# A change to a kernel

A Trainium2 kernel in raw Bass. Each change is traced through the code before it is run; then its result is given, and at the end why.

## The inputs

The reference program's inputs, by name, type and shape:

~~~text
x: float32 [4, 512, 128]
ctx_1024: float32 [4, 154, 128]
L0_attn_W_in: float32 [576, 128]
L0_attn_dw_weight: float32 [256, 4]
L0_attn_dw_bias: float32 [256]
L0_attn_W_bc: float32 [4096, 256]
L0_attn_W_out: float32 [128, 256]
L0_attn_skip: float32 [256]
L0_attn_A_log: float32 [32, 32]
L0_attn_dt_bias: float32 [32]
L0_xattn_Wq: float32 [128, 128]
L0_xattn_bq: float32 [128]
L0_xattn_Wk: float32 [128, 128]
L0_xattn_bk: float32 [128]
L0_xattn_Wv: float32 [128, 128]
L0_xattn_bv: float32 [128]
L0_ffn_gate_w: float32 [15, 128]
L0_ffn_fc1_w: float32 [15, 256, 128]
L0_ffn_fc1_b: float32 [15, 256]
L0_ffn_geglu_mult: float32 [15, 128]
L0_ffn_fc2_w: float32 [15, 128, 128]
L0_ffn_fc2_b: float32 [15, 128]
L0_ffn_s_fc1_w: float32 [512, 128]
L0_ffn_s_fc1_b: float32 [512]
L0_ffn_s_geglu_mult: float32 [256]
L0_ffn_s_fc2_w: float32 [128, 256]
L0_ffn_s_fc2_b: float32 [128]
~~~

## The kernel

This version passes the check below. Parts that the changes do not touch are left out, as marked.

~~~python
import concourse.bass as bass
from concourse import mybir
from contextlib import ExitStack
B, T, D = 4, 512, 128
DI, H, NS, DH, KW = 256, 32, 32, 8, 4
L = 32
NC = T // L
HG = 4
G = H // HG
UG = 4
U = G // UG
UT = UG * T
TT = T // 128
CT = 128 // L
S = 154
# ... lines 16 to 22 left out
BZ, BX, CZ, CX = range(4)
ORDER = [E, E + 1] + list(range(E))
AHEAD = ((UG,), (UG + 1,), (UG + 2, UG + 3), ())
HEAD = [("val", 0), ("val", 1), ("dt",), ("kd",), ("ut", 0), ("ut", 1)]
# ... lines 27 to 29 left out
REC_STEPS = 3 + 4 * (L - 1)
# ... lines 31 to 34 left out
MAIN_STEPS = 10
# ... lines 36 to 48 left out
def ring_orders():
    act = [("dtb", g) for g in range(UG)]
    dve = [("c", g) for g in range(UG)]
    for u in range(U):
        act += [("bc", u * UG + s, c) for s in range(u, UG) for c in range(4)]
        dve += [("dtn", 2 * u)] + [("rn", u * UG, c) for c in (BX, CZ, CX, BZ)]
        act += [("ub", u, c) for c in range(CT)]
        for s in range(UG):
# ... lines 57 to 60 left out
            if s + 1 < UG:
                dve += [("rn", g + 1, c) for c in (BX, CZ, CX, BZ)]
# ... lines 63 to 71 left out
def build(nc, xT, x, ctxT, WinT, Wbc, WoutT, skip, A_log, dtb, cw, cb, Wq, bq, Wk, bk, Wv, bv,
# ... lines 73 to 78 left out
    AX = mybir.AxisListType.X
    ctx = ExitStack()
    with ctx:
# ... lines 82 to 96 left out
        causal_sb = sb("causal_sb", 128, L)
        chunk_sb = sb("chunk_sb", 128, T)
        own_sb = sb("own_sb", 128, HG + 1)
# ... lines 100 to 113 left out
        NT = sb("NT", 128, 4, G * T)
        coef = sb("coef", 128, 2, G * T)
        dt_rep = sb("dt_rep", 128, G * T)
        winv = sb("winv", 128, G * T)
# ... lines 118 to 120 left out
        u_tok = sb("u_tok", 128, TT, DI)
        prod = sb("prod", 128, 2, 2, T)
        nag = sb("nag", 128, 2, T)
        dt_parts = sb("dt_parts", 128, T, dtype=bf16)
        c_parts = sb("c_parts", 128, T, dtype=bf16)
        rn = sb("rn", 128, T)
        rn_parts = sb("rn_parts", 128, 2, T, dtype=bf16)
        dX = sb("dX", 128, NC, 2, UG, DH)
        ctx_sb = sb("ctx_sb", 128, S)
        phi = sb("phi", 128, 4, G * NC)
        xres = sb("xres", 128, TT, D)
        stats = sb("stats", 128, TT, 6)
        mv = sb("mv", 128, TT, 2)
        rstd = sb("rstd", 128, TT)
# ... lines 135 to 143 stand in the diff
        v_pad = NT[:, 3, 0:2 * (T + 3)].rearrange("p (h t) -> p h t", h=2)
        log_p = NT[:, 3, 3 * T:4 * T]
        rest = NT[:, 3, UT:UT + T]
# ... lines 147 to 152 stand in the diff
            return coef[:, 0, g * T:(g + 1) * T].rearrange("p (t c m) -> p t c m", t=TT, c=CT)
        def kT(u):
            return coef[:, 1, u * UT:(u + 1) * UT].rearrange("p (s c t k) -> p s c t k", s=2, c=2, t=TT)
        wide = raw_sb[:, :, :, :].rearrange("p s c t -> p (s c t)")
        su = wide[:, 0:1024].rearrange("p (t i) -> p t i", t=TT)
        sg = wide[:, 1024:2048].rearrange("p (t i) -> p t i", t=TT)
        yf = wide[:, 2048:3072].rearrange("p (t i) -> p t i", t=TT)
        yfT = wide[:, 3072:4096].rearrange("p (j k t) -> p j k t", j=2, k=2)
        def raw(g):
            u, s = divmod(g, UG)
            if s < 2:
                return raw_sb[:, s]
            if u == 0:
                return NT[:, s, UT:2 * UT].rearrange("p (c t) -> p c t", c=4)
            return coef[:, s - 2, 0:UT].rearrange("p (c t) -> p c t", c=4)
        NTf = NT[:, :, :].rearrange("p a t -> p (a t)")
# ... lines 169 to 174 left out
        coeff = coef[:, :, :].rearrange("p a t -> p (a t)")
# ... lines 176 to 216 left out
        v_free = sig("v_free")
        pads = sig("pads")
        pad_zeros = sig("pad_zeros")
# ... lines 220 to 226 left out
        rec_steps = sig("rec_steps")
        sums_done = sig("sums_done")
        inv_done = sig("inv_done")
# ... lines 230 to 232 left out
        pool_main = sig("pool_main")
        main_steps = sig("main_steps")
        phi_done = sig("phi_done")
        um_done = sig("um_done")
        dx_psum = sig("dx_psum")
# ... lines 238 to 242 left out
        y_done = sig("y_done")
# ... lines 244 to 283 left out
        v_at = {k: i for i, k in enumerate(dve_ring)}
        def a_bank(key):
            return P[a_at[key] % 2]
        def v_bank(key):
            return P[2 + v_at[key] % 2]
        def grp(g):
            return slice(g * T, (g + 1) * T)
        def layer_norm(dve, steps, root, src, dst):
            if made(steps):
                dve.wait_ge(steps, made(steps))
            for t in range(TT):
                dve.bn_stats(stats[:, t, :], src[:, t, :]).then_inc(steps, one(steps))
            dve.wait_ge(steps, made(steps))
            for t in range(TT):
                dve.bn_aggr(mv[:, t, :], stats[:, t, :]).then_inc(steps, one(steps))
            dve.wait_ge(root, 1)
            dve.reciprocal(rstd[:, :], rstd[:, :]).then_inc(steps, one(steps))
            dve.wait_ge(steps, made(steps))
            for t in range(TT):
                dve.tensor_scalar(dst[:, t, :], src[:, t, :], mv[:, t, 0:1], rstd[:, t:t + 1],
                                           ALU.subtract, ALU.mult).then_inc(steps, one(steps))
        def split(dve, steps, parts, value, residue):
            dve.wait_ge(steps, made(steps))
            dve.tensor_copy(parts, value).then_inc(steps, one(steps))
            dve.wait_ge(steps, made(steps))
            dve.tensor_tensor(residue, value, parts, ALU.subtract).then_inc(steps, one(steps))
            dve.wait_ge(steps, made(steps))
            dve.tensor_copy(parts[64:128], residue[64:128]).then_inc(steps, one(steps))
            dve.wait_ge(steps, made(steps))
            dve.tensor_tensor(parts[96:128], residue[96:128], parts[96:128],
                              ALU.subtract).then_inc(steps, one(steps))
# ... lines 315 to 333 left out
        def head_drain(act, at, i):
# ... lines 335 to 340 left out
            else:
                act.activation(v_pad[:, i, 3:3 + T], P[k % 2][:, :], ACT.Copy).then_inc(a_free, 1)
# ... lines 343 to 346 left out
        def head_u(act, at, j):
            k = at[("ut", j)]
            act.wait_ge(a_full, k + 1)
            act.activation(u_tok[:, 2 * j:2 * j + 2, :].rearrange("p t i -> p (t i)"), P[k % 2][:, :],
                           ACT.Copy).then_inc(a_free, 1)
        def head_conv(dve, at, k):
            if k == 0:
                dve.wait_ge(a_free, at[("val", 1)] + 1)
                dve.wait_ge(pad_zeros, 1)
            for h in range(2):
                if made(conv_steps) > 1:
                    dve.wait_ge(conv_steps, made(conv_steps) - 1)
                if k == 0:
                    ins = dve.tensor_scalar(conv[:, h, :], v_pad[:, h, 0:T], cw_sb[:, h, 0:1],
                                            cb_sb[:, h:h + 1], ALU.mult, ALU.add)
                else:
                    ins = dve.scalar_tensor_tensor(
                        out=conv[:, h, :], in0=v_pad[:, h, k:k + T], scalar=cw_sb[:, h, k:k + 1],
                        in1=conv[:, h, :], op0=ALU.mult, op1=ALU.add)
                ins.then_inc(conv_steps, one(conv_steps))
        def head_dt_start(dve, at):
# ... lines 368 to 370 left out
            dve.tensor_scalar(log_p, exp_dt, -1.0 / LOG_TERMS * (-1) ** LOG_TERMS, None,
                                          ALU.mult).then_inc(dt_steps, one(dt_steps))
        def head_log(dve, k):
            dve.wait_ge(dt_steps, made(dt_steps))
            dve.scalar_tensor_tensor(
                out=log_p, in0=log_p, scalar=(1.0 if k % 2 else -1.0) / k, in1=exp_dt,
                op0=ALU.add, op1=ALU.mult).then_inc(dt_steps, one(dt_steps))
# ... lines 378 to 382 left out
        def head_c_parts(dve, at):
            dve.wait_ge(a_free, at[("kd",)] + 1)
            dve.scalar_tensor_tensor(out=log_p, in0=sig_k, scalar=K_MAX, in1=exp_dt,
                                     op0=ALU.mult, op1=ALU.mult).then_inc(dt_steps, one(dt_steps))
# ... lines 387 to 390 left out
        CONSTS = [(onehot_sb, onehot), (tiled_sb, tiled_eye), (causal_sb, causal),
                  (chunk_sb, chunk_on), (own_sb, own_head), (gw_sb, gwT), (bv_sb, bv)]
        a_in = prodf[:, 0:G]
# ... lines 394 to 397 left out
        first = {key: i for i, key in enumerate(HEAD)}
        with nc.Block() as block:
# ... lines 400 to 420 left out
            def _(pool):
                pool.memset(v_pad[:, :, 0:3], 0.0).then_inc(pad_zeros, 1)
                pool.memset(ones_sb[:, :], 1.0).then_inc(prep_pool, 1)
            @block.tensor
            def _(pe):
                for i in range(4):
                    head_product(pe, first, i, loads=6)
                for j in range(2):
                    head_transposes(pe, first, j)
            @block.vector
            def _(dve):
                for k in range(KW):
                    head_conv(dve, first, k)
                head_dt_start(dve, first)
# ... lines 435 to 437 left out
                head_c_parts(dve, first)
# ... lines 439 to 444 left out
                dve.tensor_scalar(neg_a[:, :], neg_a[:, :], -1.0, None, ALU.mult).then_inc(prep_dve, 1)
            @block.scalar
            def _(act):
                for i in range(4):
                    head_drain(act, first, i)
                head_silu(act)
                for j in range(2):
                    head_u(act, first, j)
# ... lines 453 to 456 left out
        with nc.Fori(0, B) as b:
            with nc.Block() as block:
                @block.sync
                def _(sp):
# ... lines 461 to 470 left out
                    sp.wait_ge(y_done, NC)
# ... lines 472 to 474 left out
                def _(pe):
# ... lines 476 to 480 left out
                    def ring_v(key, weights, moving):
                        k = v_at[key]
                        if k >= 2:
                            pe.wait_ge(v_free, k - 1)
# ... lines 485 to 497 left out
                    def norm_sum(u, n):
                        s, c = divmod(n, 4)
                        off = 124 - (c * 8 + s % 2 * HG)
                        pe.wait_ge(sq_done, 4 * UG * u + n + 1)
                        if u and n == 0:
                            pe.wait_ge(dx_done, 2 * HG * UG * u)
                        pe.matmul(P[4 + n // 8][:, :], onehot_sb[:, off:off + 128], sq[:, n % 2, :],
                                  start=(n % 8 == 0), stop=(n % 8 == 7)).then_inc(norm_acc, 1)
                    def u_blocks(u):
                        for c in range(CT):
                            k = a_at[("ub", u, c)]
                            pe.wait_ge(a_free, k - 1)
                            pe.matmul(P[k % 2][:, :].rearrange("p (t m) -> p t m", t=TT),
                                      tiled_sb[32 * c:32 * c + 32, :],
                                      u_tok[32 * c:32 * c + 32, :, u * 128:u * 128 + 128],
                                      start=True, stop=True).then_inc(a_full, 1)
                    def rn_cast(g):
                        pe.wait_ge(rn_steps, RN_STEPS * (g // 2 + 1))
                        for c in (BX, CZ, CX, BZ):
                            pick = (g % 2 * 4 + c) * 128
                            ring_v(("rn", g, c), rn_pick_sb[:, pick:pick + 128],
                                   rn_parts[:, g // 2 % 2, :])
                    def dt_rows_of(p):
                        ring_v(("dtn", p), dt_rows_sb[:, p * 128:p * 128 + 128], dt_parts[:, :])
                    def kt(g):
                        pe.wait_ge(main_steps, MAIN_STEPS * (g + 1))
                        for j in range(2):
                            o = a_bank(("kt", g, j))
                            pe.wait_ge(a_free, a_at[("kt", g, j)] - 1)
                            for t in range(TT):
                                last = pe.transpose(
                                    o[:, t * 128:t * 128 + 128],
                                    NT[:, 2 + j, g * T + t * 128:g * T + t * 128 + 128], eye_sb[:, :])
                            last.then_inc(a_full, 1)
                    def attend(g):
                        o = v_bank(("g", g))
                        pe.wait_ge(v_free, v_at[("g", g)] - 1)
                        for ch in range(NC):
                            s = slice(g * T + ch * L, g * T + ch * L + L)
                            for j in range(2):
                                for h in range(HG):
                                    r = slice(32 * h, 32 * h + 32)
                                    last = pe.matmul(o[r, ch * L:ch * L + L], NT[r, 2 + j, s], NT[r, j, s],
                                                     start=(j == 0), stop=(j == 1))
                        last.then_inc(v_full, 1)
                    def chunk_inputs(g):
                        pe.wait_ge(a_free, a_at[("kt", g, 1)] + 1)
                        pe.wait_ge(um_done, g + 1)
                        if g % UG == 0:
                            pe.wait_ge(norm_root, 2 * (g // UG + 1))
                        else:
                            pe.wait_ge(dx_done, 2 * HG * g)
                        for j in range(2):
                            for t in range(TT):
                                last = pe.matmul(P[4 + j][:, t * 128:t * 128 + 128],
                                                 kT(g // UG)[:, g % 2, j, t, :],
                                                 um(g)[:, t, :, :].rearrange("p c m -> p (c m)"),
                                                 start=True, stop=True)
                            last.then_inc(dx_psum, 1)
                    def outputs(u, ch):
                        t, c = divmod(ch, CT)
                        o = P[6 + t // 2]
                        if ch == 0:
                            pe.wait_ge(v_free, v_at[("g", u * UG + UG - 1)] + 1)
                        elif u == 0:
                            pe.wait_ge(xbd_done, HG * ch)
                        else:
                            pe.wait_ge(xbd_last, ch)
                        for m in range(UG):
                            g = u * UG + m
                            col = (t % 2) * DI + g * 32
                            oo = o[32 * c:32 * c + 32, col:col + 32]
                            s = slice(g * T + ch * L, g * T + ch * L + L)
                            last = pe.matmul(oo, gm[:, s], u_bd(u)[:, c, t, m * 32:m * 32 + 32],
                                             start=True, stop=(ch == 0))
                            if ch:
# ... lines 574 to 580 stand in the diff
                        k = a_at[("gate", j)]
                        pe.wait_ge(x_loaded, 32)
                        pe.wait_ge(a_free, k - 1)
                        for t in (2 * j, 2 * j + 1):
                            last = pe.matmul(P[k % 2][:, (t % 2) * DI:(t % 2 + 1) * DI],
                                             x_in[:, t * 128:t * 128 + 128], win_sb[:, 0:DI],
                                             start=True, stop=True)
                        last.then_inc(a_full, 1)
                    for u in range(U):
                        for n in range(4 * UG):
                            if u == 0:
                                bc(n // 4, n % 4)
                            elif n < 4 * (UG - 1):
                                bc(UG + 1 + n // 4, n % 4)
                            if n >= 1:
                                norm_sum(u, n - 1)
                            if u:
# ... lines 598 to 604 stand in the diff
                            g = u * UG + s
                            kt(g)
                            if s == 1:
                                chunk_inputs(g)
                                if u == 0:
                                    bc(UG, 2)
                            if s + 1 < UG:
                                rn_cast(g + 1)
                            if s != 1:
                                chunk_inputs(g)
                            if s == 2 and u == 0:
                                bc(UG, 3)
                            for k in AHEAD[s] if u == 0 else ():
                                ring_a(("dtb", k), heads_sb[:, k * 128:k * 128 + 128], dt_parts[:, :])
# ... lines 619 to 630 left out
                    def keys():
                        pe.wait_ge(dx_done, 2 * HG * G)
# ... lines 633 to 650 left out
                    def mix(j):
                        pe.wait_ge(yft_done, j + 1)
                        pe.wait_ge(v_free, len(dve_ring))
# ... lines 654 to 671 left out
                    for ch in range(8, 12):
                        outputs(U - 1, ch)
# ... lines 674 to 685 left out
                def _(act):
# ... lines 687 to 689 left out
                    def drain_dt(g):
                        act.wait_ge(a_full, a_at[("dtb", g)] + 1)
                        act.activation(coef[:, 0, grp(g)], a_bank(("dtb", g))[:, :], ACT.Copy,
                                       scale=neg_a[:, g:g + 1]).then_inc(na_done, 1)
                        act.activation(dt_rep[:, grp(g)], a_bank(("dtb", g))[:, :],
# ... lines 695 to 702 left out
                    def drain_bc(g, c):
                        act.wait_ge(a_full, a_at[("bc", g, c)] + 1)
                        if g == UG:
                            act.wait_ge(main_steps, MAIN_STEPS)
                        if g < UG:
                            squares(g, c, a_bank(("bc", g, c))[:, :])
                        act.activation(raw(g)[:, c, :], a_bank(("bc", g, c))[:, :],
                                       ACT.Copy).then_inc(a_free, 1)
                    def drain_gate(j):
                        act.wait_ge(a_full, a_at[("gate", j)] + 1)
                        act.wait_ge(main_steps, MAIN_STEPS * (UG + 1))
                        act.activation(sg[:, 2 * j:2 * j + 2, :].rearrange("p t i -> p (t i)"),
                                       a_bank(("gate", j))[:, :], ACT.Silu).then_inc(a_free, 1)
                    def drain_dx(g):
                        for j in range(2):
                            act.wait_ge(dx_psum, 2 * g + j + 1)
                            if g == UG:
                                act.wait_ge(state_steps, STATE_STEPS * (NC - 1))
                            for h in range(HG):
                                r = slice(32 * h, 32 * h + 32)
                                act.activation(
                                    dX[r, :, j, g % UG, :],
                                    P[4 + j][r, :].rearrange("p (n h d) -> p n h d", h=HG, d=DH)[:, :, h, :],
                                    ACT.Copy).then_inc(dx_done, 1)
                    def spread(ch):
                        act.wait_ge(state_steps, STATE_STEPS * ch)
                        if ch >= 2:
# ... lines 730 to 737 stand in the diff
                            act.wait_ge(sums_done, g + 1)
                            act.activation(winv[:, grp(g)], winv[:, grp(g)], ACT.Exp,
                                           scale=-1.0).then_inc(inv_done, 1)
                    def own_blocks(u):
                        for c in range(CT):
                            act.wait_ge(a_full, a_at[("ub", u, c)] + 1)
                            for h in range(HG):
                                act.activation(
                                    u_bd(u)[:, c].rearrange("p t (m h d) -> p (t m) h d", h=HG, d=DH)[:, :, h, :],
                                    a_bank(("ub", u, c))[:, :].rearrange(
                                        "p (m h d) -> p m h d", h=HG, d=DH)[:, :, h, :],
                                    ACT.Copy, scale=own_sb[:, h:h + 1]).then_inc(a_free if h == HG - 1 else ub_part, 1)
                    def norm_roots(p):
                        act.wait_ge(norm_acc, 8 * (p + 1))
                        if p:
                            act.wait_ge(rn_steps, RN_STEPS * p)
                        act.activation(rn[:, :], P[4 + p % 2][:, :], ACT.Sqrt).then_inc(norm_root, 1)
                    def logs(u):
                        for g in range(u * UG, (u + 1) * UG):
                            act.wait_ge(w_steps, 2 * (g + 1))
                            act.activation(winv[:, grp(g)], winv[:, grp(g)], ACT.Ln).then_inc(lnw_done, 1)
                    for u in range(U):
                        if u:
                            act.wait_ge(main_steps, MAIN_STEPS * UG)
                            act.wait_ge(dx_psum, 2 * UG)
                        for n in range(4 * UG):
                            if u == 0:
                                drain_bc(n // 4, n % 4)
                            else:
# ... lines 767 to 769 left out
                                squares(UG + n // 4, n % 4, raw(UG + n // 4)[:, n % 4, :])
# ... lines 771 to 776 left out
                            if u and n + 1 < NC:
                                spread(n + 1)
                        norm_roots(2 * u + 1)
                        act.wait_ge(rec_steps, REC_STEPS * (u + 1))
                        own_blocks(u)
                        for g in range(u * UG, (u + 1) * UG):
                            if g % UG >= 2:
                                act.wait_ge(dx_psum, 2 * (g - 1))
# ... lines 785 to 790 left out
                            for k in AHEAD[g] if u == 0 else ():
                                drain_dt(k)
                                drain(("c", k), coef[:, 1, grp(k)], a_bank(("c", k))[:, :], ACT.Copy)
# ... lines 794 to 821 left out
                    act.activation(rstd[:, :], mv[:, :, 1], ACT.Sqrt, bias=eps_sb[:, :]).then_inc(ln_root, 1)
                @block.gpsimd
                def _(pool):
                    pool.memset(NT[:, ZZ, 0:UT:L], 1.0).then_inc(pads, 1)
                    pool.memset(NT[:, ZZ, UT::L], 1.0).then_inc(pads, 1)
                    def find_w(g):
                        pool.wait_ge(a_free, a_at[("dtb", g)] + 1)
                        pool.wait_ge(na_done, g + 1)
                        pool.tensor_tensor(winv[:, grp(g)], dt_rep[:, grp(g)], coef[:, 0, grp(g)],
                                           ALU.mult).then_inc(w_steps, 1)
                        if g < UG:
                            pool.wait_ge(v_free, v_at[("c", g)] + 1)
                        else:
                            pool.wait_ge(a_free, a_at[("c", g)] + 1)
# ... lines 836 to 841 stand in the diff
                            "p (a j) (g c) -> p a j g c", a=2, g=UG)
# ... lines 843 to 861 stand in the diff
                            if ch >= 2 and u == 0:
# ... lines 863 to 900 stand in the diff
                            find_w((u + 2) * UG - 1)
                        states(u)
                @block.vector
                def _(dve):
                    def drain_c(g):
                        dve.wait_ge(v_full, v_at[("c", g)] + 1)
                        dve.tensor_copy(coef[:, 1, grp(g)], v_bank(("c", g))[:, :]).then_inc(v_free, one(v_free))
                    for g in range(UG):
                        drain_c(g)
                    def products(u):
                        lo, hi, M = u * UT, (u + 1) * UT, UG * NC
                        if u == 0:
                            dve.wait_ge(a_free, a_at[("dtb", UG - 1)] + 1)
                            dve.wait_ge(na_done, UG)
                            dve.wait_ge(v_free, made(v_free))
                            dve.wait_ge(pads, 2)
                        else:
                            dve.wait_ge(a_free, a_at[("c", G - 1)] + 1)
                            dve.wait_ge(na_done, G)
                            dve.wait_ge(main_steps, made(main_steps))
                        dve.tensor_copy(NT[:, ZS, lo:hi:L], coef[:, 0, lo:hi:L]).then_inc(rec_steps, one(rec_steps))
                        dve.tensor_copy(NT[:, SZ, lo:hi:L], dt_rep[:, lo:hi:L]).then_inc(rec_steps, one(rec_steps))
                        dve.tensor_copy(NT[:, SS, lo:hi:L], coef[:, 1, lo:hi:L]).then_inc(rec_steps, one(rec_steps))
                        for t in range(1, L):
                            dve.wait_ge(rec_steps, made(rec_steps) - (1 if t > 1 else 0))
                            dve.tensor_tensor(
                                step_b[:, t % 2], NT[:, 0:2, lo + t - 1:hi:L],
                                dt_rep[:, lo + t:hi:L].unsqueeze(1).to_broadcast([128, 2, M]),
                                ALU.mult).then_inc(rec_steps, one(rec_steps))
                            dve.wait_ge(rec_steps, made(rec_steps) - 1)
                            dve.tensor_tensor(
                                step_a,
                                NT[:, 2:4, lo + t - 1:hi:L].unsqueeze(1).to_broadcast([128, 2, 2, M]),
                                coef[:, :, lo + t:hi:L].unsqueeze(2).to_broadcast([128, 2, 2, M]),
                                ALU.mult).then_inc(rec_steps, one(rec_steps))
                            dve.wait_ge(rec_steps, made(rec_steps))
                            dve.tensor_tensor(NT[:, 0:2, lo + t:hi:L], NT[:, 0:2, lo + t - 1:hi:L],
                                              step_a[:, 0], ALU.add).then_inc(rec_steps, one(rec_steps))
                            dve.tensor_tensor(NT[:, 2:4, lo + t:hi:L], step_b[:, t % 2], step_a[:, 1],
                                              ALU.add).then_inc(rec_steps, one(rec_steps))
# ... lines 941 to 944 left out
                            if t in SCAN_AT:
                                g = u * UG + SCAN_AT.index(t)
                                dve.wait_ge(lnw_done, g + 1)
                                dve.tensor_tensor_scan(winv[:, grp(g)], chunk_sb[:, :], winv[:, grp(g)],
                                                       0.0, ALU.mult, ALU.add).then_inc(sums_done, 1)
                        assert made(rec_steps) == REC_STEPS * (u + 1)
                    def inverse_norms(p):
                        dve.wait_ge(norm_root, p + 1)
                        dve.tensor_scalar(rn[:, :], rn[:, :], EPS_NORM, None, ALU.add).then_inc(rn_steps, one(rn_steps))
                        dve.wait_ge(rn_steps, made(rn_steps))
                        dve.reciprocal(rn[:, :], rn[:, :]).then_inc(rn_steps, one(rn_steps))
                        dve.wait_ge(rn_steps, made(rn_steps))
                        dve.wait_ge(v_full, v_at[("dtn", p)] + 1)
                        dve.scalar_tensor_tensor(
                            out=rn[:, :], in0=v_bank(("dtn", p))[:, :], scalar=own_sb[:, HG:HG + 1],
                            in1=rn[:, :], op0=ALU.add, op1=ALU.mult).then_inc(v_free, one(v_free))
                        dve.wait_ge(v_free, made(v_free))
                        split(dve, rn_steps, rn_parts[:, p % 2, :], rn[:, :], rn[:, :])
                        assert made(rn_steps) == RN_STEPS * (p + 1)
                    def normalise(g):
                        for c in (BX, CZ, CX, BZ):
                            dve.wait_ge(a_free, a_at[("bc", g, c)] + 1)
                            dve.wait_ge(v_full, v_at[("rn", g, c)] + 1)
                            dve.tensor_tensor(raw(g)[:, c, :], raw(g)[:, c, :],
                                              v_bank(("rn", g, c))[:, :], ALU.mult).then_inc(v_free, one(v_free))
                    def plane(p, g):
                        return NT[:, p, grp(g)]
                    def before(a):
                        return a.rearrange("p (c t) -> p c t", t=L)[:, :, 0:L - 1]
                    def after(a):
                        return a.rearrange("p (c t) -> p c t", t=L)[:, :, 1:L]
                    def q_kappa(g):
# ... lines 977 to 983 stand in the diff
                        if made(main_steps) > 1:
                            dve.wait_ge(main_steps, made(main_steps) - 1)
                        dve.tensor_tensor(after(prod[:, 1, 0, :]), before(plane(ZS, g)),
                                                        after(r[:, BX, :]), ALU.mult).then_inc(main_steps, one(main_steps))
                        if made(main_steps) > 1:
                            dve.wait_ge(main_steps, made(main_steps) - 1)
                        dve.tensor_tensor(after(prod[:, 0, 0, :]), before(plane(SS, g)),
                                                        after(r[:, BZ, :]), ALU.mult).then_inc(main_steps, one(main_steps))
                        if made(main_steps) > 1:
                            dve.wait_ge(main_steps, made(main_steps) - 1)
                        dve.tensor_tensor(after(prod[:, 1, 1, :]), before(plane(SZ, g)),
                                                        after(r[:, BZ, :]), ALU.mult).then_inc(main_steps, one(main_steps))
                        dve.wait_ge(pool_main, 3 * g + 3)
                        dve.wait_ge(phi_done, g + 1)
                        if made(main_steps) > 1:
                            dve.wait_ge(main_steps, made(main_steps) - 1)
                        dve.tensor_tensor(
                            NT[:, 0:2, grp(g)], NT[:, 0:2, grp(g)],
                            r[:, CZ, :].unsqueeze(1).to_broadcast([128, 2, T]), ALU.mult).then_inc(main_steps, one(main_steps))
                        if made(main_steps) > 1:
                            dve.wait_ge(main_steps, made(main_steps) - 1)
                        dve.tensor_tensor(
                            NT[:, 2:4, grp(g)], NT[:, 2:4, grp(g)],
                            r[:, CX, :].unsqueeze(1).to_broadcast([128, 2, T]), ALU.mult).then_inc(main_steps, one(main_steps))
                        dve.wait_ge(main_steps, made(main_steps))
                        dve.tensor_tensor(NT[:, 0:2, grp(g)], NT[:, 0:2, grp(g)],
                                                        NT[:, 2:4, grp(g)], ALU.add).then_inc(main_steps, one(main_steps))
                        dve.wait_ge(main_steps, made(main_steps))
                        kv = NT[:, 2:4, grp(g)].rearrange("p j (c t) -> p j c t", t=L)
                        pv = prod[:, :, :, :].rearrange("p s j (c t) -> p s j c t", t=L)
                        dve.tensor_tensor(kv[:, :, :, 1:L], pv[:, 0, :, :, 1:L],
                                                        pv[:, 1, :, :, 1:L], ALU.subtract).then_inc(main_steps, one(main_steps))
                        dve.tensor_copy(kv[:, :, :, 0],
                                                      r[:, 0:2, :].rearrange("p j (c t) -> p j c t", t=L)[:, :, :, 0]).then_inc(main_steps, one(main_steps))
                        assert made(main_steps) == MAIN_STEPS * (g + 1)
                    def mask(g):
                        dve.wait_ge(v_full, v_at[("g", g)] + 1)
                        dve.tensor_tensor(
                            gm[:, grp(g)].rearrange("p (c t) -> p c t", t=L),
                            v_bank(("g", g))[:, :].rearrange("p (c t) -> p c t", t=L),
                            causal_sb[:, :].unsqueeze(1).to_broadcast([128, NC, L]), ALU.mult).then_inc(v_free, one(v_free))
                    for u in range(U):
                        products(u)
# ... lines 1027 to 1034 stand in the diff
                            q_kappa(g0 + s)
                            if s > 0:
                                mask(g0 + s - 1)
                            if s == 1:
                                inverse_norms(2 * u + 1)
                            if s + 1 < UG:
                                normalise(g0 + s + 1)
                        if u:
                            mask(g0 + UG - 1)
                    dve.wait_ge(main_steps, made(main_steps))
                    dve.tensor_tensor(su, u_tok[:, :, :],
                                      skip_sb[:, :].unsqueeze(1).to_broadcast([128, TT, DI]),
                                      ALU.mult).then_inc(su_done, 1)
                    def gated(j):
                        dve.wait_ge(a_free, a_at[("gate", j)] + 1)
                        dve.wait_ge(y_done, (U - 1) * NC + 8 * (j + 1))
                        dve.tensor_tensor(
                            yf[:, 2 * j:2 * j + 2, :].rearrange("p t i -> p (t i)"), P[6 + j][:, :],
                            su[:, 2 * j:2 * j + 2, :].rearrange("p t i -> p (t i)"),
                            ALU.add).then_inc(yf_steps, one(yf_steps))
                        dve.wait_ge(yf_steps, made(yf_steps))
                        dve.tensor_tensor(yf[:, 2 * j:2 * j + 2, :], yf[:, 2 * j:2 * j + 2, :],
                                          sg[:, 2 * j:2 * j + 2, :], ALU.mult).then_inc(yf_steps, one(yf_steps))
                    def residual(j):
                        dve.wait_ge(mix_full, j + 1)
                        dve.tensor_tensor(
                            xres[:, 2 * j:2 * j + 2, :], xres[:, 2 * j:2 * j + 2, :],
                            P[2 + j][:, 0:2 * D].rearrange("p (t d) -> p t d", t=2),
                            ALU.add).then_inc(ln_steps, one(ln_steps))
                    for ch in range(1, NC):
                        dve.wait_ge(state_steps, STATE_STEPS * (NC - 1 + ch))
# ... lines 1066 to 1073 stand in the diff
                        if 3 <= ch < 3 + KW:
                            head_conv(dve, a_at, ch - 3)
                        if ch == 10:
                            gated(0)
                    residual(0)
                    gated(1)
                    residual(1)
                    layer_norm(dve, ln_steps, ln_root, xres, xres)
            with nc.Block() as block:
                @block.sync
                def _(sp):
                    sp.dma_start(fb_sb, fcol).then_inc(ffn_in, 16)
                    sp.dma_start(fcb_sb[0:E + 1, :], fc2b).then_inc(ffn_in, 16)
                    sp.dma_start(fc2_raw, fc2T).then_inc(ffn_in, 16)
# ... lines 1088 to 1093 left out
                def _(pool):
                    pool.wait_ge(ffn_in, 64)
                    for e in range(NE):
                        pool.tensor_scalar(fc2_sb[:, e, :], fc2_raw[:, e, :], fb_sb[:, e, 2:3], 1.0,
                                                     ALU.mult, ALU.mult).then_inc(scaled, 1)
# ... lines 1099 to 1213 left out
                def _(dve):
# ... lines 1215 to 1224 left out
                    for t in range(TT):
                        dve.scalar_tensor_tensor(
                            out=xres[:, t, :], in0=P[0][:, t * 128:t * 128 + 128], scalar=rsum[:, t:t + 1],
                            in1=xres[:, t, :], op0=ALU.mult, op1=ALU.add).then_inc(x_steps, one(x_steps))
# ... lines 1229 to 1237 left out
                    dve.tensor_tensor(score, score, grec.unsqueeze(2).to_broadcast([128, TT, E]),
                                               ALU.mult).then_inc(route, one(route))
# ... lines 1240 to 1251 left out
                    dve.scalar_tensor_tensor(out=comb[:, :, 0:E], in0=left, scalar=0.0, in1=score,
                                                      op0=ALU.is_lt, op1=ALU.mult).then_inc(route, one(route))
                    dve.wait_ge(route, made(route))
                    dve.tensor_tensor(comb[:, :, 0:E], comb[:, :, 0:E],
                                               topsum.unsqueeze(2).to_broadcast([128, TT, E]), ALU.mult).then_inc(route, one(route))
                    assert made(route) == ROUTE_STEPS
                    dve.wait_ge(route, made(route))
                    def glu(i):
# ... lines 1260 to 1262 left out
                        dve.scalar_tensor_tensor(
                            out=act_a[:, i % 2, :], in0=P[6 + i % 2][:, :], scalar=fb_sb[:, e, 1:2],
                            in1=ga[:, i % 2, :], op0=ALU.add, op1=ALU.mult).then_inc(glu_done, 1)
                    def add_up(e):
                        dve.wait_ge(e_full, e + 1)
                        for t in range(TT):
                            if t == 0:
                                dve.wait_ge(acc_steps, made(acc_steps))
                            dve.scalar_tensor_tensor(
                                out=acc[:, t, :], in0=P[e % 2][:, t * 128:t * 128 + 128],
                                scalar=comb[:, t, e:e + 1], in1=acc[:, t, :], op0=ALU.mult, op1=ALU.add).then_inc(acc_steps, one(acc_steps))
# ... lines 1274 to 1298 left out
def kernel(**inputs):
# ... lines 1300 to 1313 left out
    pick = (np.arange(2)[:, None, None] * HG + np.arange(4)[None, :, None] * 8 + part // NS).reshape(-1)
    f = np.float32
    data = {
# ... lines 1317 to 1321 left out
        "Wbc": a["L0_attn_W_bc"].reshape(G, HG, 4, NS, 2, 128).transpose(0, 5, 2, 4, 1, 3)
# ... lines 1323 to 1345 left out
        "tiled_eye": (part[:, None] % L == part[None, :] % L).astype(f),
        "causal": (np.arange(L)[None, :] >= part[:, None] % L).astype(f),
        "chunk_on": np.tile((np.arange(T) % L != 0).astype(f), (128, 1)),
        "own_head": np.concatenate([part[:, None] // NS == np.arange(HG)[None, :],
# ... lines 1350 to 1361 left out
~~~

## The check

Each version is built for the chip and then run in the instruction-level simulator with its race detector on. The run must end, and the outputs must be finite and agree with the reference within bounds. A version can fail by a data race, a semaphore race, a deadlock, NaN or inf, wrong values, a read of memory that it has not written, or a refusal by the build. The simulator fills memory that was never written with NaN and refuses most reads of bytes that still belong to an earlier tile. The race detector takes semaphore waits and drains, with what follows from them, as order. Queue order serves between TensorE's matmuls and transposes, except in the row-tile case below; on another engine it does not order a compute instruction's write after an earlier compute instruction's read, whatever the distance. It also counts as data races, when nothing orders them, two engines on one PSUM bank and 32-partition quadrant, reads included; two matmuls from different row tiles of one tiling mode into one bank and quadrant; and two Pool instructions in which different Q7 cores both read or both write the same 16 partitions, the cores being counted from each operand's start partition. A wait on an engine's compute instruction covers its earlier compute instructions. Most reads of SBUF or PSUM bytes last written under another tensor's name are refused, padding included.

## Change 1, to the kernel above

~~~diff
--- before.py
+++ after.py
@@ -135,9 +135,15 @@
         prodf = prod[:, :, :, :].rearrange("p a b t -> p (a b t)")
         step_a = prodf[:, 0:256].rearrange("p (r j m) -> p r j m", r=2, j=2)
         step_b = prodf[:, 256:512].rearrange("p (s j m) -> p s j m", s=2, j=2)
-        x_bd = prodf[:, 512:1024].rearrange("p (s m) -> p s m", s=2)
-        X = prodf[:, 1024:1152].rearrange("p (s j m) -> p s j m", s=2, j=2)
-        st = prodf[:, 1152:1344].rearrange("p (s j m) -> p s j m", s=3, j=2)
+        def chain(u, first, end, steps):
+            room = NT[:, 2, first:end] if u == 0 else prodf[:, 512 + first:512 + end]
+            return room.rearrange("p (s m) -> p s m", s=steps)
+        def x_bd(u):
+            return chain(u, 0, 512, 2)
+        def X(u):
+            return chain(u, 512, 640, 2).rearrange("p s (j m) -> p s j m", j=2)
+        def st(u):
+            return chain(u, 640, 832, 3).rearrange("p s (j m) -> p s j m", j=2)
         conv = NT[:, 2, 0:2 * T].rearrange("p (h t) -> p h t", h=2)
         exp_dt = NT[:, 2, 2 * T:3 * T]
         sig_k = NT[:, 2, 3 * T:4 * T]
@@ -147,6 +153,8 @@
         x_next = NT[:, 1, T:2 * T]
         sq = nag
         gm = winv
+        def minus_dt_a_g(g):
+            return NT[:, 3, T:2 * T] if g == UG else nag[:, g % 2, :]
         def u_bd(u):
             return dt_rep[:, u * UT:(u + 1) * UT].rearrange("p (c t m) -> p c t m", c=CT, t=TT)
         def um(g):
@@ -574,7 +582,7 @@
                                 for j in range(2):
                                     last = pe.matmul(
                                         oo, NT[:, j, s],
-                                        x_bd[:, ch % 2, (j * UG + m) * 32:(j * UG + m) * 32 + 32],
+                                        x_bd(u)[:, ch % 2, (j * UG + m) * 32:(j * UG + m) * 32 + 32],
                                         start=False, stop=(j == 1))
                         last.then_inc(y_done, 1)
                     def gate(j):
@@ -598,7 +606,10 @@
                                 outputs(u - 1, n)
                             if n == 9:
                                 dt_rows_of(2 * u)
-                        rn_cast(u * UG)
+                            if u and n == 13:
+                                rn_cast(UG)
+                        if u == 0:
+                            rn_cast(0)
                         norm_sum(u, 4 * UG - 1)
                         u_blocks(u)
                         for s in range(UG):
@@ -730,8 +741,8 @@
                             act.wait_ge(y_done, ch - 1)
                         for h in range(HG):
                             act.activation(
-                                x_bd[:, ch % 2].rearrange("p (m h d) -> p m h d", h=HG, d=DH)[:, :, h, :],
-                                X[:, ch % 2].rearrange("p j (g d) -> p (j g) d", d=DH),
+                                x_bd(0)[:, ch % 2].rearrange("p (m h d) -> p m h d", h=HG, d=DH)[:, :, h, :],
+                                X(0)[:, ch % 2].rearrange("p j (g d) -> p (j g) d", d=DH),
                                 ACT.Copy, scale=own_sb[:, h:h + 1]).then_inc(xbd_done, 1)
                     def inverses(first, end):
                         for g in range(first, end):
@@ -836,6 +847,31 @@
                         pool.wait_ge(w_steps, 2 * g + 1)
                         pool.tensor_tensor(winv[:, grp(g)], coef[:, 1, grp(g)], winv[:, grp(g)],
                                            ALU.subtract).then_inc(w_steps, 1)
+                    def prepare(g):
+                        r = raw(g)
+                        pool.wait_ge(v_free, v_at[("rn", g, BX)] + 1)
+                        if g >= 2:
+                            pool.wait_ge(main_steps, MAIN_STEPS * (g - 1))
+                        pool.tensor_tensor(minus_dt_a_g(g), coef[:, 0, grp(g)], r[:, BX, :],
+                                           ALU.mult).then_inc(pool_main, 1)
+                        for c in (CZ, CX):
+                            pool.wait_ge(v_free, v_at[("rn", g, c)] + 1)
+                            pool.tensor_tensor(r[:, c, :], r[:, c, :], winv[:, grp(g)],
+                                               ALU.mult).then_inc(pool_main, 1)
+                        pool.wait_ge(pool_main, 3 * g + 2)
+                        pool.tensor_tensor(
+                            um(g), u_tok[:, :, g * 32:g * 32 + 32].unsqueeze(2)
+                            .to_broadcast([128, TT, CT, 32]),
+                            own_sb[:, 0:HG].unsqueeze(1).unsqueeze(3).to_broadcast([128, TT, CT, 32]),
+                            ALU.mult).then_inc(um_done, 1)
+                    def transitions(u):
+                        pool.wait_ge(rec_steps, REC_STEPS * (u + 1))
+                        for g in range(u * UG, (u + 1) * UG):
+                            pool.wait_ge(inv_done, g + 1)
+                            pool.tensor_tensor(
+                                phi[:, :, g * NC:(g + 1) * NC], NT[:, :, g * T + L - 1:(g + 1) * T:L],
+                                winv[:, g * T + L - 1:(g + 1) * T:L].unsqueeze(1)
+                                .to_broadcast([128, 4, NC]), ALU.mult).then_inc(phi_done, 1)
                     def states(u):
                         pool.wait_ge(dx_done, 2 * HG * UG * (u + 1))
                         phv = phi[:, :, u * UG * NC:(u + 1) * UG * NC].rearrange(
@@ -843,19 +879,21 @@
                         for ch in range(NC - 1):
                             if ch == 0:
                                 pool.wait_ge(main_steps, MAIN_STEPS * UG * (u + 1))
+                                if u == 0:
+                                    pool.wait_ge(v_free, v_at[("g", 1)] + 1)
                                 pool.tensor_copy(
-                                    st[:, 0], dX[:, 0].rearrange("p j g d -> p j (g d)")).then_inc(
+                                    st(u)[:, 0], dX[:, 0].rearrange("p j g d -> p j (g d)")).then_inc(
                                         state_steps, one(state_steps))
                             else:
                                 pool.wait_ge(state_steps, made(state_steps))
                                 pool.tensor_tensor(
-                                    st[:, 0], X[:, ch % 2], dX[:, ch].rearrange("p j g d -> p j (g d)"),
+                                    st(u)[:, 0], X(u)[:, ch % 2], dX[:, ch].rearrange("p j g d -> p j (g d)"),
                                     ALU.add).then_inc(state_steps, one(state_steps))
                             pool.wait_ge(state_steps, made(state_steps))
                             pool.tensor_tensor(
-                                st[:, 1:3].rearrange("p j a (g d) -> p a j g d", g=UG),
+                                st(u)[:, 1:3].rearrange("p j a (g d) -> p a j g d", g=UG),
                                 phv[:, :, :, :, ch].unsqueeze(4).to_broadcast([128, 2, 2, UG, DH]),
-                                st[:, 0].rearrange("p j (g d) -> p j g d", g=UG).unsqueeze(1)
+                                st(u)[:, 0].rearrange("p j (g d) -> p j g d", g=UG).unsqueeze(1)
                                 .to_broadcast([128, 2, 2, UG, DH]), ALU.mult).then_inc(
                                     state_steps, one(state_steps))
                             pool.wait_ge(state_steps, made(state_steps))
@@ -863,38 +901,23 @@
                                 pool.wait_ge(xbd_done, HG * (ch - 1))
                             elif ch >= 2:
                                 pool.wait_ge(xbd_last, ch - 1)
-                            pool.tensor_tensor(X[:, (ch + 1) % 2], st[:, 1], st[:, 2],
+                            pool.tensor_tensor(X(u)[:, (ch + 1) % 2], st(u)[:, 1], st(u)[:, 2],
                                                ALU.add).then_inc(state_steps, one(state_steps))
+                            if u == 0 and ch == 11:
+                                transitions(1)
+                            if u == 0 and ch == 13:
+                                prepare(UG)
                     for g in range(UG):
                         find_w(g)
                     for u in range(U):
-                        pool.wait_ge(rec_steps, REC_STEPS * (u + 1))
-                        for g in range(u * UG, (u + 1) * UG):
-                            pool.wait_ge(inv_done, g + 1)
-                            pool.tensor_tensor(
-                                phi[:, :, g * NC:(g + 1) * NC], NT[:, :, g * T + L - 1:(g + 1) * T:L],
-                                winv[:, g * T + L - 1:(g + 1) * T:L].unsqueeze(1)
-                                .to_broadcast([128, 4, NC]), ALU.mult).then_inc(phi_done, 1)
+                        if u == 0:
+                            transitions(0)
                         if u == 1:
                             pool.wait_ge(dx_psum, 2 * UG)
                             pool.memset(v_pad[:, :, 0:3], 0.0).then_inc(pad_zeros, 1)
                         for g in range(u * UG, (u + 1) * UG):
-                            r = raw(g)
-                            pool.wait_ge(v_free, v_at[("rn", g, BX)] + 1)
-                            if g >= 2:
-                                pool.wait_ge(main_steps, MAIN_STEPS * (g - 1))
-                            pool.tensor_tensor(nag[:, g % 2, :], coef[:, 0, grp(g)], r[:, BX, :],
-                                               ALU.mult).then_inc(pool_main, 1)
-                            for c in (CZ, CX):
-                                pool.wait_ge(v_free, v_at[("rn", g, c)] + 1)
-                                pool.tensor_tensor(r[:, c, :], r[:, c, :], winv[:, grp(g)],
-                                                   ALU.mult).then_inc(pool_main, 1)
-                            pool.wait_ge(pool_main, 3 * g + 2)
-                            pool.tensor_tensor(
-                                um(g), u_tok[:, :, g * 32:g * 32 + 32].unsqueeze(2)
-                                .to_broadcast([128, TT, CT, 32]),
-                                own_sb[:, 0:HG].unsqueeze(1).unsqueeze(3).to_broadcast([128, TT, CT, 32]),
-                                ALU.mult).then_inc(um_done, 1)
+                            if g != UG:
+                                prepare(g)
                             if u + 1 < U and g % UG:
                                 find_w(g - 1 + UG)
                         if u + 1 < U:
@@ -977,7 +1000,7 @@
                         r = raw(g)
                         dve.wait_ge(pool_main, 3 * g + 1)
                         dve.wait_ge(v_free, made(v_free))
-                        dve.tensor_tensor(r[:, BZ, :], r[:, BZ, :], nag[:, g % 2, :],
+                        dve.tensor_tensor(r[:, BZ, :], r[:, BZ, :], minus_dt_a_g(g),
                                                         ALU.subtract).then_inc(main_steps, one(main_steps))
                         dve.tensor_tensor(after(prod[:, 0, 1, :]), before(plane(ZZ, g)),
                                                         after(r[:, BX, :]), ALU.mult).then_inc(main_steps, one(main_steps))
@@ -1027,8 +1050,6 @@
                         dve.wait_ge(rec_steps, made(rec_steps))
                         g0 = u * UG
                         normalise(g0)
-                        if u:
-                            dve.wait_ge(y_done, NC * u)
                         for s in range(UG):
                             if s or u:
                                 dve.wait_ge(main_steps, made(main_steps))
@@ -1066,8 +1087,8 @@
                         if ch >= 2:
                             dve.wait_ge(y_done, NC + ch - 1)
                         dve.tensor_tensor(
-                            x_bd[:, ch % 2].rearrange("p (m h d) -> p m h d", h=HG, d=DH),
-                            X[:, ch % 2].rearrange("p j (g d) -> p (j g) d", d=DH).unsqueeze(2)
+                            x_bd(1)[:, ch % 2].rearrange("p (m h d) -> p m h d", h=HG, d=DH),
+                            X(1)[:, ch % 2].rearrange("p j (g d) -> p (j g) d", d=DH).unsqueeze(2)
                             .to_broadcast([128, 2 * UG, HG, DH]),
                             own_sb[:, 0:HG].unsqueeze(1).unsqueeze(3).to_broadcast([128, 2 * UG, HG, DH]),
                             ALU.mult).then_inc(xbd_last, 1)
~~~

### Trace

1. Hunks in order.
 - Views: `x_bd`, `X`, `st` become functions of u. For u=0 they are `NT[:, 2, 0:832]`; for u=1 they are `prodf[:, 512:1344]`.
 - `minus_dt_a_g(g)`: `NT[:, 3, T:2 * T]` for g=4, otherwise `nag[:, g % 2, :]`.
 - `outputs` reads `x_bd(u)`.
 - PE: `rn_cast(UG)` moves to n=13 of u=1; `rn_cast(0)` keeps its place.
 - `spread` uses `x_bd(0)` and `X(0)`.
 - Pool: `prepare(g)` and `transitions(u)` are made from the old loop bodies.
 - `states(0)` gains a `v_free` wait for mask 1, calls `transitions(1)` after ch 11 and calls `prepare(4)` after ch 13. The main loop skips both.
 - DVE: `q_kappa` reads `minus_dt_a_g(g)`, and the wait `y_done, NC * u` goes away.
 - The last DVE loop uses `x_bd(1)` and `X(1)`.

2. Sizes. For u=0, `chain(0, 0, 512, 2)` is two slots of 256, `chain(0, 512, 640, 2)` two of 64, and `chain(0, 640, 832, 3)` three of 64. For u=1 the offsets are 512:1024, 1024:1152 and 1152:1344, which equal the old ones. The shapes match their uses.

3. Are columns 0:832 of NT plane 2 free when `states(0)` starts? These columns are groups 0 and 1. Their readers are `kt(0)`, `kt(1)`, `attend(0)` and `attend(1)`, plus the products of unit 0, `phi` and `q_kappa`. Pool waits for `main_steps` 40, which covers q_kappa 0 to 3. It then waits for `v_free, v_at[("g", 1)] + 1`, which is mask(1), and mask(1) itself waits for attend(1) through `v_full`. TensorE matmuls complete in program order, so kt(1) is covered if it stands before attend(1). `attend(g)` has no wait on `main_steps` of its own, so it leans on kt. The calls of `attend` are left out. This closes on what is printed.

4. Who touches plane 2 below 832 while unit 0's outputs run? `outputs` reads `NT[:, j, s]` for j=0,1 only. `products(1)` works on columns 2048 and up. `q_kappa(4..7)` does the same. `conv` is plane 2, 0:1024, but it is written in the tail at ch 3 to 6, where DVE has already waited for `y_done` of NC+2 or more. Closed by `dve.wait_ge(y_done, NC + ch - 1)`.

5. The removed wait `y_done, NC * u`. It kept `q_kappa(4)`'s writes to `prod` off the old `x_bd`, `X` and `st` in `prodf[512:1344]`. Unit 0's chain no longer lives there. `states(1)` starts after `main_steps` 80, so q_kappa(7) has finished with `prod`. Nothing is lost here.

6. Can the chain stall? `transitions(1)` runs after ch 11 and needs `rec_steps` of 2*REC_STEPS and `inv_done` 5 to 8. ACT's `spread(13)` needs `state_steps` 39, made by ch 12, so `inverses` for unit 1 must be issued before `spread(13)`. Their calls are left out, so this stays open. `prepare(4)` after ch 13 needs `v_free` for ("rn",4,BX). PE issues `rn_cast(4)` at n=13, after `outputs(0, 13)`, which needs `xbd_done` 52 from `spread(13)`. That spread needs state_steps 39 and `y_done` 12, which `outputs(0, 11)` raises earlier on PE, so no cycle arises there.

7. `prepare(4)` early: operands. It writes `um(4)` over coef, whose products readers are covered by the rec_steps wait in `transitions(1)`. It reads `winv[:, grp(4)]` after `inv_done` 5. It writes `NT[:, 3, 512:1024]`, whose old readers attend(1) and kt(1) are covered as in step 3. All operands are in SBUF, which is legal for Pool.

8. What else names plane 3, columns 512:1024, between that write and its read? `v_pad = NT[:, 3, 0:2 * (T + 3)]` has h rows of 515, so `v_pad[:, :, 0:3]` is columns 0:3 and 515:518. The second run lies inside 512:1024. Pool writes it at the start of u=1: `pool.wait_ge(dx_psum, 2 * UG)` then `pool.memset(v_pad[:, :, 0:3], 0.0).then_inc(pad_zeros, 1)`.

9. The order on Pool now is: states(0) ch 13, `prepare(4)` (pool_main 13 to 15), ch 14, then the memset. Before the change the memset came first and the product went to `nag[:, 0, :]`. The zeros therefore land on columns 3 to 5 of the finished product for group 4. The two Pool writes are ordered with each other, since `pool.wait_ge(pool_main, 3 * g + 2)` with g=4 covers the first.

10. Is DVE's read ordered with the memset? `q_kappa(4)` does `dve.wait_ge(pool_main, 3 * g + 1)`, so 13, and `dve.wait_ge(v_free, made(v_free))`, then reads `minus_dt_a_g(4)`, columns 512:1024. Count 13 is reached by the first instruction of prepare(4), before the memset. In the batch loop `pad_zeros` is waited for only in `head_conv` k=0, in the tail. The other DVE waits before this read are on `rec_steps`, `main_steps`, `v_full` and `a_free`, and none is raised by Pool after the memset.

11. The other direction: does the memset wait for the read? Its own wait is `dx_psum` 8, met in unit 0. Between prepare(4) and the memset stands ch 14, with waits on `state_steps` and `xbd_done` 52. The latter comes from `spread(13)`, whose `y_done` 12 comes from outputs of unit 0. None of these depends on q_kappa(4), whose increment would be main_steps 41. A write on Pool and a read on DVE of columns 515:518 are left without any order.

12. Values: if the memset lands first, three tokens of group 4 lose `minus_dt_a_g`, and `r[:, BZ, :]` comes out wrong there. If the read lands first, the values are right. Either way the pair is unordered in batch 0.

13. Remaining place: `x_bd(1)` in the tail is written by DVE after `state_steps` of unit 1, with `y_done` guarding reuse. It is unchanged in bytes.

14. Weighing: the pad memset against `q_kappa(4)`'s read is unordered on every schedule, and is met in the first batch. Wrong values depend on the timing of the same pair, and a stall through the unseen `inverses` placement is only possible. The forecast is a data race on `NT[:, 3, 515:518]`.

Verdict before the run: it fails with a data race (chance of passing: 4 in 100).

### Result

The version failed with a data race.

~~~text
RaceCondition: Single-core race (core 0)
WRITE(NT) without proper synchronization with prior op READ(NT) which is DVE instruction #386, but this WRITE is only synchronized with DVE instructions through #384.
Prior Instruction I-3777 : DVE TensorTensor wait:S[v_free]>=31 out=[dt.float32@raw_sb_set:[[4096, 128], [1, 512]]] in=[dt.float32@raw_sb_set:[[4096, 128], [1, 512]], dt.float32@NT_set+12800:[[16384, 128], [1, 512]]] op=AluOpType.subtract  update:S[main_steps]++1
Current Instruction I-2964 :  PL Memset wait:S[dx_psum]>=8 out=[dt.float32@NT_set+12288:[[16384, 128], [515, 2], [1, 3]]] mode=Const constant=0  update:S[pad_zeros]++1
~~~

## Trying a fix

Steps 8 to 11 found this fault. The Pool memset of `v_pad[:, :, 0:3]`, with `S[dx_psum]>=8`, reaches columns 515:518 of plane 3. DVE instruction #386, the subtract in `q_kappa(4)`, reads that plane from `NT_set+12800`, yet Pool is ordered only through #384.

~~~diff
--- before.py
+++ after.py
@@ -915,4 +915,5 @@
                         if u == 1:
                             pool.wait_ge(dx_psum, 2 * UG)
+                            pool.wait_ge(main_steps, MAIN_STEPS * UG + 1)
                             pool.memset(v_pad[:, :, 0:3], 0.0).then_inc(pad_zeros, 1)
                         for g in range(u * UG, (u + 1) * UG):
~~~

Count 41 of `main_steps` is the subtract in `q_kappa(4)`, so the zeros land after the only read of the product. That subtract needs `pool_main` 13 and the normalised group 4, both reachable before the memset, so no cycle shows on the printed lines. The risk left is in unprinted lines: `head_drain` writes the same columns through `v_pad`, and its place for the next batch is not shown, though likely late. A second hidden fault is possible but less likely. Chance of passing: 85 in 100.

The patched version passed the check.

The pass confirms that the wait orders the memset behind the subtract, so the patch cures the race; the patched version was not run on a chip. It gives up letting Pool start the memset before that subtract. Placing the memset after `prepare(UG + 2)` would also serve, since that call already waits for `main_steps` 50; that placement was not run. The forecast's place for `head_drain` is a guess at left-out lines. Its `v_pad[:, i, 3:3 + T]` is columns 3:515 and 518:1030 of plane 3, so it overlaps the group 4 product but not the columns that the memset writes.

## Why change 1 failed

The deciding rule, from the Trainium skill's architecture page, is that engines are ordered only by semaphores. Before the change the group 4 product went to `nag[:, 0, :]`, so `q_kappa(4)` did not read the memset's columns. The memset's wait for `dx_psum` 8 had to cover only unit 0's older readers. On a chip, an early memset would zero three values of the product in each partition before the read. That outcome is not run.

The trace in hindsight. The forecast was right, by the real cause. Steps 8 to 11 decided it. Recounted, step 10's list of the other DVE waits is incomplete, since `products(1)` also waits on `na_done` and `lnw_done`, and the calls before it on `phi_done` and `norm_root`. The `phi_done` counts of unit 0 are made before `states(0)`. Neither `na_done` nor `lnw_done` depends on a Pool instruction after the memset, because every `find_w` is called before `states(0)`, so the conclusion of step 10 stands. Step 3 rested on left-out calls of `attend`, so its sentence that this closes on what is printed says too much. Step 6 rested on left-out calls of the inverses. The failing run already bears on step 6: the subtract had executed, which needs `pool_main` 13 and so `transitions(1)` finished. The patched version keeps `transitions(1)` after ch 11 and `prepare(UG)` after ch 13, and its run ended, so the possible stall did not occur. Step 12's wrong values were not shown; in the failing run the read came first.

To carry over. When a buffer is moved into borrowed columns and its producer is hoisted earlier, list every other view of those columns, small strided pads included, and check that each write to them is ordered before the producer's write, if what it wrote is no longer needed, or after the last read of the product.
